# A change to a kernel

A Trainium2 kernel in Tile for eight cores. Each change is traced through the code before it is run; then its result is given, and at the end why.

## The inputs

From the reference program:

~~~python
kernel_name = 'mk_adaln_d1_jaxref_r2_a84835'
~~~

The reference program's inputs, by name, type and shape, before any split over the cores:

~~~text
L0_attn_x: bfloat16 [4, 2048, 512]
L0_attn_W_kv_down: bfloat16 [512, 128]
L0_attn_W_k_up: bfloat16 [128, 512]
L0_attn_W_v_up: bfloat16 [128, 512]
L0_attn_W_q: bfloat16 [512, 512]
L0_attn_W_q_rope: bfloat16 [512, 32]
L0_attn_W_k_rope: bfloat16 [128, 32]
L0_attn_W_o: bfloat16 [512, 512]
L0_ffn_W_r: bfloat16 [512, 512]
L0_ffn_W_k: bfloat16 [512, 512]
L0_ffn_W_v: bfloat16 [512, 512]
L0_ffn_mu_r: bfloat16 [512]
L0_ffn_mu_k: bfloat16 [512]
L0_c: bfloat16 [4, 512]
L0_wmod: bfloat16 [512, 3072]
~~~

## The kernel

This version passes the check below.

~~~python
import numpy as np
import concourse.bass as bass
from concourse import mybir
F32 = mybir.dt.float32
BF16 = mybir.dt.bfloat16
ACT = mybir.ActivationFunctionType
OP = mybir.AluOpType
T = 2048
D = 512
NH = 16
SHIFT = 16.0
def input_shard_spec():
    return {
        "L0_attn_x": (("core_a", "core_b"), None, None),
        "L0_c": (("core_a", "core_b"), None),
    }
def _tables():
    inv = 1.0 / 10000.0 ** (np.arange(0, 32, 2, dtype=np.float32) / 32)
    fr = np.outer(np.arange(T, dtype=np.float32), inv.astype(np.float32)).astype(np.float32)
    cos, sin = np.cos(fr).T, np.sin(fr).T
    cs = np.concatenate([cos, cos, -sin, sin], axis=0).astype(np.float32)
    sel = np.zeros((2, 128, 2), np.float32)
    sel[0, :, 0] = 1.0
    sel[1, :, 1] = 1.0
    return np.ascontiguousarray(cs), sel
def kernel(tc, ins, outs):
    nc = tc.nc
    out = outs[0]
    x_d = ins["L0_attn_x"]
    cs_np, sel_np = _tables()
    cs_d = nc.inline_tensor(cs_np, name="rope_cs")
    sel_d = nc.inline_tensor(sel_np, name="half_sel")
    pid = nc.partition_id()
    half = pid % 2
    peer = pid + 1 - 2 * half
    offs = [512 * half, 512 * (3 - half), 512 * (1 - half), 1024 * (1 - half)]
    from contextlib import ExitStack
    with ExitStack() as st:
        E = st.enter_context
        cst = E(tc.tile_pool(name="cst", bufs=1))
        tmp = E(tc.tile_pool(name="tmp", bufs=2))
        ptp = E(tc.tile_pool(name="ptp", bufs=5))
        post = E(tc.tile_pool(name="post", bufs=1))
        ps_s = E(tc.tile_pool(name="ps_s", bufs=2, space=bass.MemoryType.PSUM))
        ps_a = E(tc.tile_pool(name="ps_a", bufs=2, space=bass.MemoryType.PSUM))
        ps_m = E(tc.tile_pool(name="ps_m", bufs=2, space=bass.MemoryType.PSUM))
        dr = E(tc.tile_pool(name="dr", bufs=1, space=bass.MemoryType.DRAM))
        cnt = [0]
        def mtile(shape, dt=F32):
            cnt[0] += 1
            return ps_m.tile(shape, dt, tag="m", name=f"m{cnt[0]}")
        x_own = cst.tile([128, 8, D], BF16, name="x_own")
        tabs = {}
        sel = cst.tile([128, 2], F32, name="sel")
        def xsrc(j):
            return x_d[0, bass.ds(offs[j], 512), :].rearrange("(t p) d -> p t d", p=128)
        nc.sync.dma_start(out=x_own[:, 0:4, :], in_=xsrc(0))
        cT = cst.tile([128, 4], BF16, name="cT")
        nc.scalar.dma_start(out=cT[:], in_=ins["L0_c"][:, :].rearrange("o (k p) -> p (o k)", p=128))
        wm_v = ins["L0_wmod"][:, :].rearrange("(k p) n -> p k n", p=128)
        def load_w(name, key, cols, eng):
            t = cst.tile([128, 4, cols], BF16, name=name)
            eng.dma_start(out=t[:], in_=ins[key][:, :].rearrange("(k p) n -> p k n", p=128))
            return t
        wms = {}
        def load_wm(n, eng):
            wms[n] = tmp.tile([128, 4, 512], BF16, tag="ld", name=f"wm{n}", bufs=4)
            eng.dma_start(out=wms[n][:], in_=wm_v[:, :, 512 * n:512 * (n + 1)])
        load_wm(0, nc.scalar)
        load_wm(1, nc.scalar)
        wkvd = load_w("wkvd", "L0_attn_W_kv_down", 128, nc.sync)
        wku = cst.tile([128, 512], BF16, name="wku")
        nc.sync.dma_start(out=wku[:], in_=ins["L0_attn_W_k_up"][:, :])
        wvu = cst.tile([128, 512], BF16, name="wvu")
        nc.sync.dma_start(out=wvu[:], in_=ins["L0_attn_W_v_up"][:, :])
        wkr = cst.tile([128, 64], BF16, name="wkr")
        nc.sync.dma_start(out=wkr[:, 0:32], in_=ins["L0_attn_W_k_rope"][:, :])
        wqr = cst.tile([128, 4, 64], BF16, name="wqr")
        nc.sync.dma_start(out=wqr[:, :, 0:32], in_=ins["L0_attn_W_q_rope"][:, :].rearrange("(k p) n -> p k n", p=128))
        wq = load_w("wq", "L0_attn_W_q", 512, nc.sync)
        nc.sync.dma_start(out=sel[:], in_=sel_d[bass.ds(half, 1), :, :].rearrange("o p n -> p (o n)"))
        def load_tab(j):
            tabs[j] = tmp.tile([64, 512], F32, tag="tab", name=f"tab{j}")
            nc.sync.dma_start(out=tabs[j][:], in_=cs_d[:, bass.ds(offs[j], 512)])
        load_tab(0)
        nc.sync.dma_start(out=x_own[:, 4:8, :], in_=xsrc(1))
        xt = {0: x_own[:, 0:4, :], 1: x_own[:, 4:8, :]}
        for j in (2, 3):
            t = tmp.tile([128, 4, D], BF16, tag="ld", name=f"xo{j}", bufs=4)
            nc.sync.dma_start(out=t[:], in_=xsrc(j))
            xt[j] = t
        wo = load_w("wo", "L0_attn_W_o", 512, nc.sync)
        muk = cst.tile([128, 4], BF16, name="muk")
        mur = cst.tile([128, 4], BF16, name="mur")
        nc.sync.dma_start(out=muk[:], in_=ins["L0_ffn_mu_k"][:].rearrange("(k p) -> p k", p=128))
        nc.sync.dma_start(out=mur[:], in_=ins["L0_ffn_mu_r"][:].rearrange("(k p) -> p k", p=128))
        ident = cst.tile([128, 128], BF16, name="ident")
        nc.gpsimd.memset(ident[:], 0.0)
        nc.gpsimd.affine_select(out=ident[:], in_=ident[:], compare_op=OP.not_equal, fill=1.0, base=0, pattern=[[-1, 128]], channel_multiplier=1)
        mhalf = cst.tile([128, 8], F32, name="mhalf")
        nc.gpsimd.memset(mhalf[:], -0.5)
        nshift = cst.tile([128, 1], F32, name="nshift")
        nc.gpsimd.memset(nshift[:], -SHIFT)
        nc.vector.tensor_copy(wkr[:, 32:48], wkr[:, 16:32])
        nc.vector.tensor_copy(wkr[:, 48:64], wkr[:, 0:16])
        nc.vector.tensor_copy(wqr[:, :, 32:48], wqr[:, :, 16:32])
        nc.vector.tensor_copy(wqr[:, :, 48:64], wqr[:, :, 0:16])
        cth = cst.tile([128, 4], F32, name="cth")
        nc.scalar.activation(cth[:], cT[:], ACT.Tanh, scale=0.5)
        sT = cst.tile([128, 4], BF16, name="sT")
        ch = cst.tile([128, 4], F32, name="ch")
        nc.vector.tensor_scalar(ch[:], cT[:], 0.5, None, OP.mult)
        nc.vector.scalar_tensor_tensor(sT[:], cth[:], 1.0, ch[:], OP.add, OP.mult)
        sTb = cst.tile([128, 4, 128], BF16, name="sTb")
        nc.vector.tensor_copy(sTb[:], sT[:].unsqueeze(2).broadcast_to([128, 4, 128]))
        mods = cst.tile([128, 16], F32, name="mods")
        def colmods(n, dst0, plus):
            p = mtile([128, 4])
            for j in range(4):
                for k in range(4):
                    nc.tensor.matmul(p[:, j:j + 1], wms[n][:, k, 128 * j:128 * (j + 1)], sT[:, k:k + 1], start=(k == 0), stop=(k == 3))
            nc.vector.tensor_scalar(mods[:, dst0:dst0 + 4], p[:], plus, None, OP.add)
        colmods(0, 0, 0.0)
        colmods(1, 4, 1.0)
        gab = cst.tile([128, D], BF16, name="gab")
        gbb = cst.tile([128, D], BF16, name="gbb")
        wop = wo
        def gate_row(n, dst, k2):
            p = mtile([128, D])
            for k in range(4):
                nc.tensor.matmul(p[:], sTb[:, k, :], wms[n][:, k, :], start=(k == 0), stop=(k == 3))
            sg = post.tile([128, D], BF16, tag="sg", name=f"sg{n}", bufs=1)
            nc.vector.tensor_scalar(sg[:], p[:], 0.0, 2.0, OP.is_ge, OP.mult)
            nc.vector.tensor_scalar(sg[:], sg[:], -1.0, None, OP.add)
            ab = post.tile([128, D], F32, tag="ab", name=f"ab{n}", bufs=1)
            nc.vector.tensor_tensor(ab[:], p[:], sg[:], OP.mult)
            nc.vector.tensor_scalar(ab[:], ab[:], 0.25, k2, OP.max, OP.mult)
            nc.vector.tensor_tensor(dst[:], ab[:], sg[:], OP.mult)
        wT = {}
        def ffn_weight(name, key):
            nat = tmp.tile([128, 4, D], BF16, tag="ld", name=f"nat_{name}", bufs=4)
            nc.sync.dma_start(out=nat[:], in_=ins[key][:, :].rearrange("(k p) n -> p k n", p=128))
            t = cst.tile([128, 4, D], BF16, name=f"wT_{name}")
            wT[name] = t
            def step(c):
                def f():
                    p = mtile([128, 4, 128], BF16)
                    for k in range(4):
                        nc.tensor.transpose(p[:, k, :], nat[:, k, 128 * c:128 * (c + 1)], ident[:])
                    if name == "v":
                        nc.vector.tensor_tensor(t[:, c, :], p[:].rearrange("p a b -> p (a b)"), gbb[:], OP.mult)
                    else:
                        nc.vector.tensor_copy(t[:, c, :], p[:].rearrange("p a b -> p (a b)"))
                return f
            return [step(c) for c in range(4)]
        kp = cst.tile([128, 8, T], BF16, name="kp")
        qp = cst.tile([128, 8, 1024], BF16, name="qp")
        qf = qp
        vp = cst.tile([128, 16, NH, 33], BF16, name="vp")
        nc.gpsimd.memset(vp[:, :, :, 32:33], 1.0)
        def prologue(j):
            steps = []
            S = steps.append
            ctx = {}
            x = xt[j]
            c0 = 512 * j
            def s_ln():
                if j:
                    load_tab(j)
                mv = tmp.tile([128, 4, 2], F32, tag="mv", name=f"mv{j}")
                for t in range(4):
                    bs = tmp.tile([128, 6], F32, tag="bs", name=f"bs{j}_{t}")
                    nc.vector.bn_stats(bs[:], x[:, t, :])
                    nc.vector.bn_aggr(mv[:, t, :], bs[:])
                ve = tmp.tile([128, 4], F32, tag="ve", name=f"ve{j}")
                nc.vector.tensor_scalar(ve[:], mv[:, :, 1], 1e-5, None, OP.add)
                rs = tmp.tile([128, 4], F32, tag="rs", name=f"rs{j}")
                nc.gpsimd.tensor_tensor(rs[:], ve[:], mhalf[:, 0:4], OP.pow)
                xn = tmp.tile([128, 4, D], BF16, tag="xn", name=f"xn{j}", bufs=1)
                for t in range(4):
                    nc.vector.tensor_scalar(xn[:, t, :], x[:, t, :], mv[:, t, 0:1], rs[:, t:t + 1], OP.subtract, OP.mult)
                ctx["xn"] = xn
                ctx["hT"] = tmp.tile([128, 4, 512], BF16, tag="hT", name=f"hT{j}")
            S(s_ln)
            def s_tr(c):
                def f():
                    p = mtile([128, 4, 128], BF16)
                    for t in range(4):
                        nc.tensor.transpose(p[:, t, :], ctx["xn"][:, t, 128 * c:128 * (c + 1)], ident[:])
                    o = ctx["hT"][:, c, :]
                    i = p[:].rearrange("p a b -> p (a b)")
                    if j == 0 and c % 2 == 0:
                        nc.scalar.activation(o, i, ACT.Identity, bias=mods[:, c:c + 1], scale=mods[:, 4 + c:5 + c])
                    else:
                        nc.vector.tensor_scalar(o, i, mods[:, 4 + c:5 + c], mods[:, c:c + 1], OP.mult, OP.add)
                return f
            for c in range(4):
                S(s_tr(c))
            def s_ckv():
                p = mtile([128, 512])
                for c in range(4):
                    nc.tensor.matmul(p[:], wkvd[:, c, :], ctx["hT"][:, c, :], start=(c == 0), stop=(c == 3))
                ck = tmp.tile([128, 512], BF16, tag="ck", name=f"ck{j}")
                nc.vector.tensor_copy(ck[:], p[:])
                ctx["ck"] = ck
            S(s_ckv)
            def s_rope(which):
                def f():
                    p = mtile([128, 512])
                    if which == "k":
                        nc.tensor.matmul(p[0:64, :], wkr[:], ctx["ck"][:], start=True, stop=True)
                    else:
                        for c in range(4):
                            nc.tensor.matmul(p[0:64, :], wqr[:, c, :], ctx["hT"][:, c, :], start=(c == 0), stop=(c == 3))
                    t1 = tmp.tile([32, 512], F32, tag="t1", name=f"t1{which}{j}", bufs=1)
                    t2 = tmp.tile([32, 512], F32, tag="t2", name=f"t2{which}{j}", bufs=1)
                    nc.vector.tensor_tensor(t1[:], p[0:32, :], tabs[j][0:32, :], OP.mult)
                    nc.vector.tensor_tensor(t2[:], p[32:64, :], tabs[j][32:64, :], OP.mult)
                    r = tmp.tile([32, 512], BF16, tag="rp", name=f"rp{which}{j}")
                    nc.vector.tensor_tensor(r[:], t1[:], t2[:], OP.add)
                    dst = kp if which == "k" else qp
                    for a in (32, 96):
                        nc.sync.dma_start(out=dst[a:a + 32, :, c0:c0 + 512], in_=r[:].unsqueeze(1).broadcast_to([32, 8, 512]))
                return f
            S(s_rope("k"))
            def s_up(which):
                ctx[which] = None
                def f(m):
                    def g():
                        if ctx[which] is None:
                            ctx[which] = tmp.tile([128, 4, 512], BF16, tag="up", name=f"up{which}{j}")
                        p = mtile([128, 512])
                        if which == "k":
                            nc.tensor.matmul(p[:], wku[:, 128 * m:128 * (m + 1)], ctx["ck"][:], start=True, stop=True)
                        else:
                            for c in range(4):
                                nc.tensor.matmul(p[:], wq[:, c, 128 * m:128 * (m + 1)], ctx["hT"][:, c, :], start=(c == 0), stop=(c == 3))
                        if j == 0 and m % 2 == 0:
                            nc.scalar.copy(ctx[which][:, m, :], p[:])
                        else:
                            nc.vector.tensor_copy(ctx[which][:, m, :], p[:])
                        if m == 3:
                            dst = kp if which == "k" else qp
                            for a in range(4):
                                lo = 64 * (a % 2)
                                nc.sync.dma_start(
                                    out=dst[lo:lo + 32, (a // 2)::2, c0:c0 + 512],
                                    in_=ctx[which][32 * a:32 * (a + 1), :, :],
                                )
                    return g
                return [f(m) for m in range(4)]
            steps.extend(s_up("k"))
            if j < 2:
                S(s_rope("q"))
                steps.extend(s_up("q"))
            def s_v(t):
                def f():
                    p = mtile([128, 512])
                    nc.tensor.matmul(p[:], ctx["ck"][:, 128 * t:128 * (t + 1)], wvu[:], start=True, stop=True)
                    o = vp[:, 4 * j + t, :, 0:32]
                    i = p[:].rearrange("p (h d) -> p h d", d=32)
                    if j == 0 and t % 2 == 0:
                        nc.scalar.copy(o, i)
                    else:
                        nc.vector.tensor_copy(o, i)
                return f
            for t in range(4):
                S(s_v(t))
            return steps
        def s_qf(p):
            def f():
                t = tmp.tile([128, 512], BF16, tag="qft", name=f"qft{p}", bufs=1)
                nc.gpsimd.tensor_scalar(t[:], qp[:, p, 512:1024], sel[:, 0:1], None, OP.mult)
                u = tmp.tile([128, 512], BF16, tag="qfu", name=f"qfu{p}", bufs=1)
                nc.gpsimd.tensor_scalar(u[:], qp[:, p, 0:512], sel[:, 1:2], None, OP.mult)
                nc.gpsimd.tensor_tensor(qf[:, p, 0:512], t[:], u[:], OP.add)
            return f
        olow = [cst.tile([128, NH, 33], F32, name=f"olow{i}") for i in range(4)]
        ohx = [cst.tile([128, NH, 33], F32, name=f"ohx{i}") for i in range(4)]
        def segment(kind, i, pump):
            if kind == "L":
                q, kts = qp[:, :, 128 * i:128 * (i + 1)], [i] + list(range(i))
                diag = i
            elif kind == "F":
                q, kts, diag = qf[:, :, 128 * i:128 * (i + 1)], [12, 13, 14, 15], -1
            else:
                q = qp[:, :, 512 + 128 * i:512 + 128 * (i + 1)]
                kts = [4 + i] + list(range(4, 4 + i)) + [0, 1, 2, 3, 8, 9, 10, 11]
                diag = 4 + i
            blocks = [(p, kt) for p in range(8) for kt in kts]
            acc = {}
            done = [0, 0]
            for g0 in range(0, len(blocks), 4):
                grp = blocks[g0:g0 + 4]
                s = ps_s.tile([128, 2, 512], F32, tag="s", name=f"s{kind}{i}_{g0}")
                for b, (p, kt) in enumerate(grp):
                    for h in range(2):
                        nc.tensor.matmul(
                            s[:, h, 128 * b:128 * (b + 1)],
                            kp[64 * h:64 * (h + 1), p, 128 * kt:128 * (kt + 1)],
                            q[64 * h:64 * (h + 1), p, :],
                            start=True, stop=True,
                        )
                n = 128 * len(grp)
                pt = ptp.tile([128, 2, 512], BF16, tag="pt", name=f"pt{kind}{i}_{g0}")
                nc.scalar.activation(pt[:, :, 0:n], s[:, :, 0:n], ACT.Exp, bias=nshift[:], scale=0.125)
                for b, (p, kt) in enumerate(grp):
                    if kt == diag:
                        a = pt[:, :, 128 * b:128 * (b + 1)]
                        nc.gpsimd.affine_select(out=a, in_=a, compare_op=OP.is_ge, fill=0.0, base=0, pattern=[[0, 2], [1, 128]], channel_multiplier=-1)
                for b, (p, kt) in enumerate(grp):
                    bank = p // 4
                    if bank not in acc:
                        acc[bank] = ps_a.tile([128, 512], F32, tag="acc", name=f"acc{kind}{i}_{bank}")
                    for h in range(2):
                        hd = 2 * p + h
                        o = acc[bank][:, 33 * (hd - 8 * bank):33 * (hd - 8 * bank + 1)]
                        first = done[bank] == 0
                        done[bank] += 1
                        nc.tensor.matmul(
                            o, pt[:, h, 128 * b:128 * (b + 1)], vp[:, kt, hd, :],
                            start=first, stop=(done[bank] == 8 * len(kts)), skip_group_check=True,
                        )
                    if done[bank] == 8 * len(kts):
                        finish_bank(kind, i, bank, acc[bank])
                pump()
            if kind == "F":
                pass
        def finish_bank(kind, i, bank, acc):
            a = acc[:, 0:264].rearrange("p (h d) -> p h d", d=33)
            lo, hx = olow[i][:, 8 * bank:8 * bank + 8, :], ohx[i][:, 8 * bank:8 * bank + 8, :]
            if kind == "L":
                nc.vector.tensor_copy(lo, a)
            elif kind == "F":
                nc.vector.scalar_tensor_tensor(lo, a, sel[:, 1:2], lo, OP.mult, OP.add)
                nc.vector.tensor_scalar(hx, a, sel[:, 0:1], None, OP.mult)
            else:
                nc.vector.tensor_tensor(hx, a, hx, OP.add)
        h2 = [cst.tile([128, 4, 513], BF16, name=f"h2_{s}") for s in range(2)]
        x2s = [x_own[:, r, :] for r in range(8)]
        def post_attn(hi, i):
            o = ohx[i] if hi else olow[i]
            r = 4 * hi + i
            c = {}
            def s1():
                rc = post.tile([128, NH, 1], F32, tag="rc", name=f"rc{r}")
                nc.vector.reciprocal(rc[:], o[:, :, 32:33])
                an = post.tile([128, NH, 32], BF16, tag="an", bufs=2, name=f"an{r}")
                nc.vector.tensor_tensor(an[:], o[:, :, 0:32], rc[:].broadcast_to([128, NH, 32]), OP.mult)
                c["an"] = an
            def s2():
                p = mtile([128, 4, 128], BF16)
                anf = c["an"][:].rearrange("p h d -> p (h d)")
                for k in range(4):
                    nc.tensor.transpose(p[:, k, :], anf[:, 128 * k:128 * (k + 1)], ident[:])
                aT = post.tile([128, 4, 128], BF16, tag="aT", bufs=2, name=f"aT{r}")
                nc.vector.tensor_copy(aT[:], p[:])
                c["aT"] = aT
            def s3():
                p = mtile([128, D])
                for k in range(4):
                    nc.tensor.matmul(p[:], c["aT"][:, k, :], wop[:, k, :], start=(k == 0), stop=(k == 3))
                x2 = x2s[r]
                nc.vector.tensor_tensor(x2, p[:], x2, OP.add)
                bs = post.tile([128, 6], F32, tag="bs2", name=f"bs2{r}")
                nc.vector.bn_stats(bs[:], x2)
                mv = post.tile([128, 2], F32, tag="mv2", name=f"mv2{r}")
                nc.vector.bn_aggr(mv[:], bs[:])
                ve = post.tile([128, 1], F32, tag="ve2", name=f"ve2{r}")
                nc.vector.tensor_scalar(ve[:], mv[:, 1:2], 1e-5, None, OP.add)
                rs = post.tile([128, 1], F32, tag="rs2", name=f"rs2{r}")
                nc.gpsimd.tensor_tensor(rs[:], ve[:], mhalf[:, 0:1], OP.pow)
                xn = post.tile([128, D], BF16, tag="xn2", bufs=2, name=f"xn2{r}")
                nc.vector.tensor_scalar(xn[:], x2, mv[:, 0:1], rs[:], OP.subtract, OP.mult)
                c["xn"] = xn
            def s4():
                p = mtile([128, 4, 128], BF16)
                for k in range(4):
                    nc.tensor.transpose(p[:, k, :], c["xn"][:, 128 * k:128 * (k + 1)], ident[:])
                for k in range(4):
                    nc.vector.tensor_scalar(h2[hi][:, k, 1 + 128 * i:1 + 128 * (i + 1)], p[:, k, :], mods[:, 12 + k:13 + k], mods[:, 8 + k:9 + k], OP.mult, OP.add)
            return [s1, s2, s3, s4]
        gath = [dr.tile([8, 128, D], BF16, name=f"gath{r}") for r in range(8)]
        def post_ffn(hi, i):
            r = 4 * hi + i
            c = {}
            cur = h2[hi][:, :, 1 + 128 * i:1 + 128 * (i + 1)]
            prv = h2[hi][:, :, 128 * i:128 * (i + 1)]
            def s1():
                d = post.tile([128, 4, 128], BF16, tag="d", name=f"d{r}")
                nc.gpsimd.tensor_tensor(d[:], cur, prv, OP.subtract)
                for nm, mu in (("k", muf[:, 0:4]), ("r", muf[:, 4:8])):
                    xk = post.tile([128, 4, 128], BF16, tag="x" + nm, name=f"x{nm}{r}")
                    for k in range(4):
                        nc.vector.scalar_tensor_tensor(xk[:, k, :], d[:, k, :], mu[:, k:k + 1], prv[:, k, :], OP.mult, OP.add)
                    c[nm] = xk
            def s2():
                p = mtile([128, 4, 128])
                for m in range(4):
                    for k in range(4):
                        nc.tensor.matmul(p[:, m, :], wT["k"][:, k, 128 * m:128 * (m + 1)], c["k"][:, k, :], start=(k == 0), stop=(k == 3))
                rl = post.tile([128, 4, 128], BF16, tag="rl", name=f"rl{r}")
                nc.vector.tensor_scalar(rl[:], p[:], 0.0, None, OP.max)
                ka = post.tile([128, 4, 128], BF16, tag="ka", name=f"ka{r}")
                nc.gpsimd.tensor_tensor(ka[:], rl[:], rl[:], OP.mult)
                c["ka"] = ka
            def s3():
                p = mtile([128, D])
                for k in range(4):
                    nc.tensor.matmul(p[:], c["r"][:, k, :], wT["r"][:, k, :], start=(k == 0), stop=(k == 3))
                th = post.tile([128, D], BF16, tag="th", name=f"th{r}")
                nc.scalar.activation(th[:], p[:], ACT.Tanh, scale=0.5)
                c["th"] = th
            def s4():
                p = mtile([128, D])
                for k in range(4):
                    nc.tensor.matmul(p[:], c["ka"][:, k, :], wT["v"][:, k, :], start=(k == 0), stop=(k == 3))
                u = post.tile([128, D], F32, tag="u", name=f"u{r}")
                nc.vector.scalar_tensor_tensor(u[:], c["th"][:], 1.0, p[:], OP.add, OP.mult)
                ob = post.tile([128, D], BF16, tag="ob", name=f"ob{r}", bufs=3)
                nc.gpsimd.tensor_tensor(ob[:], u[:], x2s[r], OP.add)
                c["ob"] = ob
                send(r, ob)
            return [s1, s2, s3, s4]
        halo_l = cst.tile([128, 8, 4], BF16, name="halo_l")
        halo_h = cst.tile([128, 8, 4], BF16, name="halo_h")
        cc = E(tc.collective(replica_groups=[list(range(8))], shared_outs=[g[:] for g in gath] + [halo_l[:], halo_h[:]], sems=10))
        incs = {}
        def send(r, ob):
            incs[r] = cc.remote_dma_broadcast_einops(gath[r][:], ob[:], remote_sem=cc.sems[r], repeat="R p f -> S R p f")
        def store(hi, i):
            def f():
                r = 4 * hi + i
                cc.wait_inc(cc.sems[r], incs[r], acquire=[gath[r][:]])
                g = gath[r][:].rearrange("(b h) p f -> h b p f", h=2)
                for hf in range(2):
                    t0 = (512 * (3 - hf) if hi else 512 * hf) + 128 * i
                    nc.sync.dma_start(out=out[:, t0:t0 + 128, :], in_=g[hf])
            return f
        muf = cst.tile([128, 8], F32, name="muf")
        nc.vector.tensor_copy(muf[:, 0:4], muk[:])
        nc.vector.tensor_copy(muf[:, 4:8], mur[:])
        halo_dr = dr.tile([8, 128, 4], BF16, name="halo_dr")
        for f in prologue(0):
            f()
        queue = []
        def make_pump(n):
            def pump():
                for _ in range(n):
                    if queue:
                        queue.pop(0)()
            return pump
        queue.extend(prologue(1))
        queue.extend(prologue(3))
        def s_mods():
            load_wm(2, nc.sync)
            gate_row(2, gab, 1.0)
            for k in range(4):
                nc.vector.tensor_tensor(wo[:, k, :], wo[:, k, :], gab[:], OP.mult)
        def s_mods2():
            load_wm(3, nc.sync)
            load_wm(4, nc.sync)
            load_wm(5, nc.sync)
            colmods(3, 8, 0.0)
            colmods(4, 12, 1.0)
            gate_row(5, gbb, 0.5)
        for i in (3, 0, 1, 2):
            segment("L", i, make_pump(2))
        while queue:
            queue.pop(0)()
        for p in range(8):
            s_qf(p)()
        queue.extend(prologue(2))
        queue.append(s_mods)
        queue.append(s_mods2)
        for nm, key in (("k", "L0_ffn_W_k"), ("r", "L0_ffn_W_r"), ("v", "L0_ffn_W_v")):
            queue.extend(ffn_weight(nm, key))
        for i in (3, 0, 1, 2):
            segment("F", i, make_pump(1))
        while queue:
            queue.pop(0)()
        hsem = {}
        def halo_low():
            zero_col(0)
        def zero_col(hi):
            pass
        def halo_send(hi):
            def f():
                hs = post.tile([128, 4], BF16, tag="hs", name=f"hs{hi}")
                nc.vector.tensor_copy(hs[:].unsqueeze(2), h2[hi][:, :, 512:513])
                with_halo[hi] = cc2.remote_dma_broadcast_einops(
                    (halo_l, halo_h)[hi][:], hs[:], remote_sem=cc2.sems[8 + hi], repeat="R p c -> S p R c")
            return f
        def halo_recv(hi):
            def f():
                hb = (halo_l, halo_h)[hi]
                cc2.wait_inc(cc2.sems[8 + hi], with_halo[hi], acquire=[hb[:]])
                pr = post.tile([128, 4], BF16, tag="pr", name=f"pr{hi}")
                nc.sync.dma_start(out=pr[:], in_=hb[:].rearrange("p (b h) c -> p b h c", h=2)[:, bass.ds(pid // 2, 1), bass.ds(1 - half, 1), :].rearrange("p b h c -> p (b h c)"))
                col = h2[hi][:, :, 0:1]
                if hi == 0:
                    nc.vector.tensor_scalar(col, pr[:].unsqueeze(2), sel[:, 1:2], None, OP.mult)
                else:
                    t = post.tile([128, 4, 1], F32, tag="prt", name="prt")
                    nc.vector.tensor_scalar(t[:], pr[:].unsqueeze(2), sel[:, 0:1], None, OP.mult)
                    nc.vector.scalar_tensor_tensor(col, h2[0][:, :, 512:513], sel[:, 1:2], t[:], OP.mult, OP.add)
            return f
        with_halo = {}
        cc2 = cc
        queue.extend(post_attn(0, 3))
        queue.append(halo_send(0))
        for i in range(3):
            queue.extend(post_attn(0, i))
        queue.append(halo_recv(0))
        for i in range(4):
            queue.extend(post_ffn(0, i))
        segment("H", 3, make_pump(1))
        queue.extend(post_attn(1, 3))
        queue.append(halo_send(1))
        segment("H", 0, make_pump(1))
        queue.extend(post_attn(1, 0))
        queue.append(halo_recv(1))
        queue.extend(post_ffn(1, 0))
        for i in range(4):
            queue.append(store(0, i))
        segment("H", 1, make_pump(1))
        queue.extend(post_attn(1, 1))
        queue.extend(post_ffn(1, 1))
        segment("H", 2, make_pump(1))
        queue.extend(post_attn(1, 2))
        queue.extend(post_ffn(1, 2))
        queue.extend(post_ffn(1, 3))
        for i in range(4):
            queue.append(store(1, i))
        while queue:
            queue.pop(0)()
~~~

## The check

Each version is built for the chip and then run in the instruction-level simulator with its race detector on. The run must end, and the outputs must be finite and agree with the reference within bounds. A version can fail by a data race, a semaphore race, a deadlock, NaN or inf, wrong values, a read of memory that it has not written, or a refusal by the build. The simulator fills memory that was never written with NaN and refuses most reads of bytes that still belong to an earlier tile. Tile gives a tile its slot at its first write; tiles of one tag take their slots in the order in which the code first writes them, while other ready work may be reordered; a deadlock over slots is found when the kernel is built.

## Change 1, to the kernel above

~~~diff
--- before.py
+++ after.py
@@ -8,7 +8,6 @@
 T = 2048
 D = 512
 NH = 16
-SHIFT = 16.0
 def input_shard_spec():
     return {
         "L0_attn_x": (("core_a", "core_b"), None, None),
@@ -42,7 +41,7 @@
         ptp = E(tc.tile_pool(name="ptp", bufs=5))
         post = E(tc.tile_pool(name="post", bufs=1))
         ps_s = E(tc.tile_pool(name="ps_s", bufs=2, space=bass.MemoryType.PSUM))
-        ps_a = E(tc.tile_pool(name="ps_a", bufs=2, space=bass.MemoryType.PSUM))
+        ps_a = E(tc.tile_pool(name="ps_a", bufs=1, space=bass.MemoryType.PSUM))
         ps_m = E(tc.tile_pool(name="ps_m", bufs=2, space=bass.MemoryType.PSUM))
         dr = E(tc.tile_pool(name="dr", bufs=1, space=bass.MemoryType.DRAM))
         cnt = [0]
@@ -99,8 +98,6 @@
         nc.gpsimd.affine_select(out=ident[:], in_=ident[:], compare_op=OP.not_equal, fill=1.0, base=0, pattern=[[-1, 128]], channel_multiplier=1)
         mhalf = cst.tile([128, 8], F32, name="mhalf")
         nc.gpsimd.memset(mhalf[:], -0.5)
-        nshift = cst.tile([128, 1], F32, name="nshift")
-        nc.gpsimd.memset(nshift[:], -SHIFT)
         nc.vector.tensor_copy(wkr[:, 32:48], wkr[:, 16:32])
         nc.vector.tensor_copy(wkr[:, 48:64], wkr[:, 0:16])
         nc.vector.tensor_copy(wqr[:, :, 32:48], wqr[:, :, 16:32])
@@ -270,28 +267,41 @@
         def s_qf(p):
             def f():
                 t = tmp.tile([128, 512], BF16, tag="qft", name=f"qft{p}", bufs=1)
-                nc.gpsimd.tensor_scalar(t[:], qp[:, p, 512:1024], sel[:, 0:1], None, OP.mult)
+                nc.vector.tensor_scalar(t[:], qp[:, p, 512:1024], sel[:, 0:1], None, OP.mult)
                 u = tmp.tile([128, 512], BF16, tag="qfu", name=f"qfu{p}", bufs=1)
-                nc.gpsimd.tensor_scalar(u[:], qp[:, p, 0:512], sel[:, 1:2], None, OP.mult)
-                nc.gpsimd.tensor_tensor(qf[:, p, 0:512], t[:], u[:], OP.add)
+                nc.vector.tensor_scalar(u[:], qp[:, p, 0:512], sel[:, 1:2], None, OP.mult)
+                nc.vector.tensor_tensor(qf[:, p, 0:512], t[:], u[:], OP.add)
             return f
         olow = [cst.tile([128, NH, 33], F32, name=f"olow{i}") for i in range(4)]
         ohx = [cst.tile([128, NH, 33], F32, name=f"ohx{i}") for i in range(4)]
-        def segment(kind, i, pump):
+        def segment(kind, i, on_start=None, on_end=None):
+            def setup():
+                if on_start:
+                    on_start()
+                if kind == "L":
+                    return qp[:, :, 128 * i:128 * (i + 1)]
+                if kind == "F":
+                    return qf[:, :, 128 * i:128 * (i + 1)]
+                return qp[:, :, 512 + 128 * i:512 + 128 * (i + 1)]
             if kind == "L":
-                q, kts = qp[:, :, 128 * i:128 * (i + 1)], [i] + list(range(i))
-                diag = i
+                kts, diag = [i] + list(range(i)), i
             elif kind == "F":
-                q, kts, diag = qf[:, :, 128 * i:128 * (i + 1)], [12, 13, 14, 15], -1
+                kts, diag = [12, 13, 14, 15], -1
             else:
-                q = qp[:, :, 512 + 128 * i:512 + 128 * (i + 1)]
-                kts = [4 + i] + list(range(4, 4 + i)) + [0, 1, 2, 3, 8, 9, 10, 11]
-                diag = 4 + i
+                kts, diag = [4 + i] + list(range(4, 4 + i)) + [0, 1, 2, 3, 8, 9, 10, 11], 4 + i
             blocks = [(p, kt) for p in range(8) for kt in kts]
-            acc = {}
-            done = [0, 0]
+            c = {"acc": None, "q": None}
+            out_groups = []
             for g0 in range(0, len(blocks), 4):
-                grp = blocks[g0:g0 + 4]
+                out_groups.append(group(kind, i, g0, blocks, diag, c, setup, on_end))
+            return out_groups
+        def group(kind, i, g0, blocks, diag, c, setup, on_end):
+            grp = blocks[g0:g0 + 4]
+            st = {}
+            def score():
+                if g0 == 0:
+                    c["q"] = setup()
+                q = c["q"]
                 s = ps_s.tile([128, 2, 512], F32, tag="s", name=f"s{kind}{i}_{g0}")
                 for b, (p, kt) in enumerate(grp):
                     for h in range(2):
@@ -301,34 +311,37 @@
                             q[64 * h:64 * (h + 1), p, :],
                             start=True, stop=True,
                         )
-                n = 128 * len(grp)
                 pt = ptp.tile([128, 2, 512], BF16, tag="pt", name=f"pt{kind}{i}_{g0}")
-                nc.scalar.activation(pt[:, :, 0:n], s[:, :, 0:n], ACT.Exp, bias=nshift[:], scale=0.125)
+                nc.scalar.activation(pt[:], s[:], ACT.Exp, scale=0.125)
                 for b, (p, kt) in enumerate(grp):
                     if kt == diag:
                         a = pt[:, :, 128 * b:128 * (b + 1)]
                         nc.gpsimd.affine_select(out=a, in_=a, compare_op=OP.is_ge, fill=0.0, base=0, pattern=[[0, 2], [1, 128]], channel_multiplier=-1)
+                st["pt"] = pt
+            def pv():
+                pt = st["pt"]
+                if g0 == 0:
+                    c["acc"] = [ps_a.tile([128, 512], F32, tag=f"acc{h}", name=f"acc{kind}{i}_{h}") for h in range(2)]
+                acc = c["acc"]
+                last = g0 + 4 >= len(blocks)
                 for b, (p, kt) in enumerate(grp):
-                    bank = p // 4
-                    if bank not in acc:
-                        acc[bank] = ps_a.tile([128, 512], F32, tag="acc", name=f"acc{kind}{i}_{bank}")
+                    for ho, half_rows in ((0, 0), (1, 1), (1, 0), (0, 1)):
+                        hd = 2 * p + ho
+                        r0 = 64 * half_rows
+                        nc.tensor.matmul(
+                            acc[ho][:, 33 * p:33 * (p + 1)],
+                            pt[r0:r0 + 64, ho, 128 * b:128 * (b + 1)], vp[r0:r0 + 64, kt, hd, :],
+                            start=(g0 == 0 and b == 0 and half_rows == ho), stop=(last and b == 3 and half_rows != ho), skip_group_check=True,
+                        )
+                if last:
                     for h in range(2):
-                        hd = 2 * p + h
-                        o = acc[bank][:, 33 * (hd - 8 * bank):33 * (hd - 8 * bank + 1)]
-                        first = done[bank] == 0
-                        done[bank] += 1
-                        nc.tensor.matmul(
-                            o, pt[:, h, 128 * b:128 * (b + 1)], vp[:, kt, hd, :],
-                            start=first, stop=(done[bank] == 8 * len(kts)), skip_group_check=True,
-                        )
-                    if done[bank] == 8 * len(kts):
-                        finish_bank(kind, i, bank, acc[bank])
-                pump()
-            if kind == "F":
-                pass
-        def finish_bank(kind, i, bank, acc):
+                        finish_bank(kind, i, h, acc[h])
+                    if on_end:
+                        on_end()
+            return score, pv
+        def finish_bank(kind, i, h, acc):
             a = acc[:, 0:264].rearrange("p (h d) -> p h d", d=33)
-            lo, hx = olow[i][:, 8 * bank:8 * bank + 8, :], ohx[i][:, 8 * bank:8 * bank + 8, :]
+            lo, hx = olow[i][:, h::2, :], ohx[i][:, h::2, :]
             if kind == "L":
                 nc.vector.tensor_copy(lo, a)
             elif kind == "F":
@@ -444,12 +457,6 @@
         for f in prologue(0):
             f()
         queue = []
-        def make_pump(n):
-            def pump():
-                for _ in range(n):
-                    if queue:
-                        queue.pop(0)()
-            return pump
         queue.extend(prologue(1))
         queue.extend(prologue(3))
         def s_mods():
@@ -464,21 +471,6 @@
             colmods(3, 8, 0.0)
             colmods(4, 12, 1.0)
             gate_row(5, gbb, 0.5)
-        for i in (3, 0, 1, 2):
-            segment("L", i, make_pump(2))
-        while queue:
-            queue.pop(0)()
-        for p in range(8):
-            s_qf(p)()
-        queue.extend(prologue(2))
-        queue.append(s_mods)
-        queue.append(s_mods2)
-        for nm, key in (("k", "L0_ffn_W_k"), ("r", "L0_ffn_W_r"), ("v", "L0_ffn_W_v")):
-            queue.extend(ffn_weight(nm, key))
-        for i in (3, 0, 1, 2):
-            segment("F", i, make_pump(1))
-        while queue:
-            queue.pop(0)()
         hsem = {}
         def halo_low():
             zero_col(0)
@@ -507,30 +499,67 @@
             return f
         with_halo = {}
         cc2 = cc
-        queue.extend(post_attn(0, 3))
-        queue.append(halo_send(0))
-        for i in range(3):
-            queue.extend(post_attn(0, i))
-        queue.append(halo_recv(0))
+        def drain():
+            while queue:
+                queue.pop(0)()
+        def interleave(*chains):
+            out, ch = [], [list(c) for c in chains]
+            while any(ch):
+                for c in ch:
+                    if c:
+                        out.append(c.pop(0))
+            return out
+        ffnw = {}
+        def ffn_load(name, key):
+            def f():
+                ffnw[name] = ffn_weight(name, key)
+            return f
+        def f_start():
+            drain()
+            for p in range(8):
+                s_qf(p)()
+            queue.extend(prologue(2))
+            queue.append(s_mods)
+            queue.append(s_mods2)
+            for nm, key in (("k", "L0_ffn_W_k"), ("r", "L0_ffn_W_r"), ("v", "L0_ffn_W_v")):
+                queue.extend(ffn_weight(nm, key))
+        def h_start():
+            drain()
+        def low_done():
+            queue.extend(post_attn(0, 3) + [halo_send(0)])
+            queue.extend(interleave(*[post_attn(0, i) for i in range(3)]))
+            queue.append(halo_recv(0))
+            queue.extend(interleave(*[post_ffn(0, i) for i in range(2)]))
+            queue.extend(interleave(*[post_ffn(0, i) for i in range(2, 4)]))
+        def h3_done():
+            queue.extend(post_attn(1, 3) + [halo_send(1)])
+            queue.extend(store(0, i) for i in range(4))
+        def h0_done():
+            queue.extend(post_attn(1, 0) + [halo_recv(1)] + post_ffn(1, 0))
+        def h1_done():
+            queue.extend(post_attn(1, 1) + post_ffn(1, 1))
+        groups = []
+        for i in (3, 0, 1, 2):
+            groups += segment("L", i)
+        for i in (3, 0, 1, 2):
+            groups += segment("F", i, on_start=f_start if i == 3 else None, on_end=low_done if i == 2 else None)
+        hend = {3: h3_done, 0: h0_done, 1: h1_done}
+        for i in (3, 0, 1, 2):
+            groups += segment("H", i, on_start=h_start if i == 3 else None, on_end=hend.get(i))
+        DEPTH = 2
+        for n, (score, pv) in enumerate(groups):
+            score()
+            for _ in range(2 if n < 20 else 1):
+                if queue:
+                    queue.pop(0)()
+            if n >= DEPTH:
+                groups[n - DEPTH][1]()
+        for n in range(len(groups) - DEPTH, len(groups)):
+            groups[n][1]()
+        drain()
+        for f in interleave(post_attn(1, 2)):
+            f()
+        for f in interleave(post_ffn(1, 2), post_ffn(1, 3)):
+            f()
         for i in range(4):
-            queue.extend(post_ffn(0, i))
-        segment("H", 3, make_pump(1))
-        queue.extend(post_attn(1, 3))
-        queue.append(halo_send(1))
-        segment("H", 0, make_pump(1))
-        queue.extend(post_attn(1, 0))
-        queue.append(halo_recv(1))
-        queue.extend(post_ffn(1, 0))
-        for i in range(4):
-            queue.append(store(0, i))
-        segment("H", 1, make_pump(1))
-        queue.extend(post_attn(1, 1))
-        queue.extend(post_ffn(1, 1))
-        segment("H", 2, make_pump(1))
-        queue.extend(post_attn(1, 2))
-        queue.extend(post_ffn(1, 2))
-        queue.extend(post_ffn(1, 3))
-        for i in range(4):
-            queue.append(store(1, i))
-        while queue:
-            queue.pop(0)()
+            store(1, i)()
~~~

### Trace

1. The diff, hunk by hunk.
 - `SHIFT` and `nshift` go, and Exp loses its bias.
 - `ps_a` goes to `bufs=1`, with tags `acc0` and `acc1` replacing `acc`.
 - `s_qf` moves from gpsimd to vector.
 - `segment` returns (score, pv) pairs, with q taken lazily in `setup`.
 - `group.score` writes `s` and `pt`.
 - `group.pv` splits each P·V product into two 64-row halves, and its accumulators are chosen by head parity.
 - `finish_bank` uses `h::2` views of `olow` and `ohx`.
 - `make_pump` and the segment loops go. They are replaced by `f_start`, `h_start`, `low_done`, `h3_done`, `h0_done`, `h1_done`, `interleave` and a loop with `DEPTH = 2`.

2. PSUM space. `ps_s` has 2 slots of [128, 2, 512] fp32, which is 2 banks each and 4 in all. `ps_a` has two tags with one slot each, 2 banks. `ps_m` has 2 banks. The sum is 8 of 8, so it fits.

3. Exp without the shift. The subtracted constant scaled numerator and denominator alike, because the 33rd column of `vp` is 1.0 and `post_attn` divides by it. The queries and keys come from layer-normed activations, so an exponent near 88 is not indicated by the printed lines. `pt[:]` now covers all 512 columns. The block count is 8·len(kts), always a multiple of 4, so every group has four blocks and no column of `s` is left unwritten.

4. `s_qf` on vector. `t` and `u` are read from `qp` before the add overwrites `qp[:, p, 0:512]`, which is `qf`. The operands are SBUF tiles starting at partition 0, so the engine accepts them. Could an L score still need the old columns? All L scores are emitted before F's first `score()` calls `f_start`. Only P·V work lags, and that reads `pt` and `vp`. Closed.

5. Pipeline order. L has 8+2+4+6 = 20 groups, F has 4·8 = 32, and H has 24+18+20+22 = 84. The L phase pumps 40 steps against 20+15 = 35 queued, and `f_start` drains the rest, so kt 12 to 15 exist before F. `h_start` drains `prologue(2)`, the gates and the ffn weights at n = 52, before the first H score reads kt 8 to 11. At n = 53 the last F `pv` runs and calls `low_done`, after all `olow` updates. The last two `pv` calls run before `post_attn(1, 2)`. Each reader follows its writer.

6. Slots. `pt` has 5 slots and about 3 are live. Does `interleave` deadlock on small tags? Three `post_attn` chains use `an`, `aT` and `xn2` with 2 slots each. The third `an` needs the first chain's transposes. The third `aT` needs the first chain's s3 matmuls, whose `m` slot comes from the second chain's `aT` copy. The third `xn2` needs the first chain's s4 transposes, and their `m` slot is freed by an x2 add that does not depend on it.
 In the `post_ffn` pairs, `xr` of the second chain needs s3 of the first. That needs an `m` slot freed by `rl` of the first, ready work that may be reordered ahead. `th` of the second needs `u` of the first, whose `m` slot is freed by the first `th`. No cycle appears.

7. Stores and halos. The queue is first in, first out, so `low_done`'s sends set `incs[0..3]` before `h3_done`'s stores read them, and `halo_send(1)` precedes `halo_recv(1)`. Each semaphore keeps its one send and one wait, as its index shows.

8. Accumulation flags in `pv`. For `ho` 0 the first write is pair (0,0), and `half_rows == ho` gives `start`. For `ho` 1 it is (1,1), also with `start`. One start per bank opens the group, and later columns find clear bits and overwrite. `finish_bank` reads column 33p of bank h as head 2p+h, matching `olow[i][:, h::2, :]`. The arithmetic is right if the writes land in order.

9. Do they land in order? The pair order per block is `((0, 0), (1, 1), (1, 0), (0, 1))`, with operands `pt[r0:r0 + 64, ho, ...]` and `vp[r0:r0 + 64, ...]`. The row tile follows the operands' start partition. First block, p = 0:
 - matmul 1: rows 0-63, bank `acc0`, start;
 - matmul 2: rows 64-127, bank `acc1`, start;
 - matmul 3: rows 0-63, bank `acc1`;
 - matmul 4: rows 64-127, bank `acc0`.
 Matmuls 2 and 3 are adjacent, sit in different row tiles, and write the same 33 columns of all 128 partitions of `acc1`. At the next block, its matmul 1 (rows 0-63, `acc0`) follows matmul 4 (rows 64-127, `acc0`). The same clash recurs in a middle group and in the last.

10. Is there anything that separates them? The Trainium skill's PSUM page says different row tiles cannot access one PSUM bank at the same time and that software must synchronize them. It reports error 1004 or wrong sums for two such writes. The TensorE page says matmuls on distinct row groups run concurrently, about 4 ns apart. It also says they start and end in program order, but that order does not keep the streams apart while both are in flight. Tile gives two TensorE instructions queue order only, so no semaphore stands between matmuls 2 and 3.

11. Contrast with the score matmuls, which also use row tiles 0 and 64. They write `s[:, h, ...]`, and each h is 512 fp32, a full 2 KiB bank. Row tile 0 always writes bank 0 of the slot and row tile 64 bank 1, so they never share. The removed P·V used all 128 rows, a single row tile. The hazard is new with this change.

12. Weighing. Slots, ordering, flags and operand legality all close. The row-half split puts both row tiles into each accumulator bank with nothing ordering them, from the first `pv` on and on every schedule. The forecast is a PSUM bank conflict reported as a data race at the first L group's P·V matmuls. The remaining doubt is whether queue order is accepted as enough.

Verdict before the run: it fails with a data race (chance of passing: 17 in 100).

### Result

The version failed with a data race.

~~~text
concourse.bass_interp.WorkerRaceCondition: Worker process crashed during simulation: 1 (exit code 1), 2 (exit code 1), 3 (exit code 1), 4 (exit code 1), 5 (exit code 1), 6 (exit code 1), 7 (exit code 1), 8 (exit code 1)
Worker 1 raised bass_rust.PsumBankConflict: PSUM bank conflict (core 0): PE WRITE(accL3_1_476) and the earlier PE WRITE(accL3_1_476) both use PSUM bank 5, partitions 0-31, and nothing orders them: the earlier instruction is PE instruction #274 and engine PE is only synchronized with PE instructions through #252. PSUM collision: two Tensor Engine matmuls from different row tiles (stationary operands at SBUF partitions 64 and 0, tiling mode 64x128) write the same PSUM bank quadrant (partitions 0-127 and 0-127) without ordering. The PE array runs different row tiles of one tiling mode concurrentl [cut]
Prior Instruction I-478 :  PE Matmult out=[dt.float32@accL3_1_476_set:[[512, 128], [1, 33]]] in=[dt.bfloat16@vp_219_set+542289:[[8448, 64], [1, 33]], dt.bfloat16@ptL3_0_392_set+66048:[[1024, 64], [1, 128]]] start_tensor_calc=True stop_tensor_calc=False tile_size=(64, 128) tile_position=(64, 0) ldweights=False  layer=timed_kernel
Current Instruction I-479 :  PE Matmult out=[dt.float32@accL3_1_476_set:[[512, 128], [1, 33]]] in=[dt.bfloat16@vp_219_set+1617:[[8448, 64], [1, 33]], dt.bfloat16@ptL3_0_392_set+512:[[1024, 64], [1, 128]]] start_tensor_calc=False stop_tensor_calc=False tile_size=(64, 128) tile_position=(0, 0) ldweights=False  layer=timed_kernel
Prior Instruction Traceback:
File "kernel.py", line 556, in kernel
groups[n - DEPTH][1]()
File "kernel.py", line 331, in pv
nc.tensor.matmul(
~~~

## Trying a fix

Step 9 found this: the message's instruction #274 (I-478, rows 64-127) and I-479 (rows 0-63) are its matmuls 2 and 3 on `accL3_1`, bank 5. Separate banks for row tiles would need 10 of 8, so each head gets one 128-row product.

~~~diff
--- before.py
+++ after.py
@@ -326,11 +326,10 @@
                 last = g0 + 4 >= len(blocks)
                 for b, (p, kt) in enumerate(grp):
-                    for ho, half_rows in ((0, 0), (1, 1), (1, 0), (0, 1)):
+                    for ho in range(2):
                         hd = 2 * p + ho
-                        r0 = 64 * half_rows
                         nc.tensor.matmul(
                             acc[ho][:, 33 * p:33 * (p + 1)],
-                            pt[r0:r0 + 64, ho, 128 * b:128 * (b + 1)], vp[r0:r0 + 64, kt, hd, :],
-                            start=(g0 == 0 and b == 0 and half_rows == ho), stop=(last and b == 3 and half_rows != ho), skip_group_check=True,
+                            pt[:, ho, 128 * b:128 * (b + 1)], vp[:, kt, hd, :],
+                            start=(g0 == 0 and b == 0), stop=(last and b == 3), skip_group_check=True,
                         )
                 if last:
~~~

Every P·V product now spans 128 rows, so no two row tiles meet in an accumulator bank; the score halves still write separate banks. Each accumulator has one start per segment, at its first block. PSUM stays at 8 banks, and the lag, lazy queries and parity banks stay. What remains is a hidden fault: an overflow in Exp without the shift, or a slot cycle in the interleaved chains. The recount finds no slot cycle, so passing is likely. Chance of passing: 85 in 100.

The patched version passed the check.

The run confirms that 128-row P·V products clear the conflict; the patched version was not run on a chip. The patch cures the fault but gives up the change's split into row halves. The try's "would need 10 of 8" holds only while both parity accumulators stay open. Eight heads at a time fill 264 columns, so one bank per row half also fits in `ps_a`'s two banks, with a sum at the end.

## Why change 1 failed

The Trainium skill on PSUM gives the deciding rule: different row tiles may not write one bank quadrant at the same time, and software must order them. Tile's queue order does not. Before the change, each P·V product covered all 128 rows, so one row tile wrote each accumulator bank.

A chip would meet this fault too: the skill reports error 1004 for such writes at 4 or more fp32 columns, and these have 33. This kernel was not run on a chip.

The trace in hindsight. Steps 9 and 10 decided it. Step 5 is false on who empties the queue, though the order it concludes holds. The 40 pumped steps leave `f_start` nothing to drain, and the F groups run all 29 steps that `f_start` queues (15 + 2 + 12) by n = 48, so `h_start` finds the queue empty at n = 52.

The group counts 20, 32 and 84, the 35 queued steps and the 8 banks recount correctly. The result settles step 12's doubt: queue order is not accepted between row tiles.

Step 3 rested partly on a guess about the size of the exponent. The patched version also runs Exp without the shift, so in the simulator no overflow stopped it; a chip was not run. The slot chains of step 6 stand unchanged in the patched version, which built.

To carry over. When a matmul's contraction is split into row halves, list for each PSUM bank the start partitions of the operands that write it. Two row tiles of one tiling mode in one bank quadrant with only TensorE queue order between them conflict, so each row tile gets its own bank, or a wait or an explicit drain orders the writes of the two row tiles, or the product keeps all its rows in one matmul.
